# A change to a kernel

A Trainium2 kernel in raw Bass. Each change is traced through the code before it is run; then its result is given, and at the end why.

## The inputs

From the reference program:

~~~python
kernel_name = 'mk_xattn_ffn_d1_seqx_r8_5c5219'
~~~

The reference program's inputs, by name, type and shape:

~~~text
x: float32 [1, 1024, 128]
ctx_1024: float32 [1, 6404, 128]
mask_BxS2_bf1: bool [1, 6404]
L0_xattn_Wq: float32 [128, 1024]
L0_xattn_Wk: float32 [128, 256]
L0_xattn_Wv: float32 [128, 256]
L0_xattn_Wo: float32 [1024, 128]
L0_xattn_rel_pos_bias: float32 [16, 384]
L0_ffn_weight: float32 [128, 128]
L0_ffn_aux_weight1: float32 [128, 128]
L0_ffn_aux_weight2: float32 [128, 128]
L0_ffn_bias: float32 [128]
~~~

## The kernel

This version passes the check below.

~~~python
from contextlib import ExitStack
import concourse.bass as bass
from concourse import mybir
ALU = mybir.AluOpType
ACT = mybir.ActivationFunctionType
AX = mybir.AxisListType
F32 = mybir.dt.float32
F32R = mybir.dt.float32r
BF16 = mybir.dt.bfloat16
U8 = mybir.dt.uint8
P = 128
ROWS = 1024
KEYS = 6404
DM = 128
HEADS = 16
GROUPS = 4
REP = HEADS // GROUPS
D = 64
CLIP = 383
CHUNK = 512
CHUNKS = -(-KEYS // CHUNK)
KEYS_PAD = CHUNKS * CHUNK
PAD_TILES = KEYS_PAD // 128 - KEYS // 128
TILES = -(-KEYS // P)
UNIT = 512
HALVES = ROWS // UNIT
BLOCKS = UNIT // P
VCOLS = 3 * D + 1
VLO = 2 * D + 1
ONES = 2 * D
MASKED = -1.0e9
PEN = float(2 ** 30)
ROW_NEGMAX_HI, ROW_PEN, ROW_NEGMAX_LO = 64, 65, 96
EPS = 1e-5
PIECE = 1024
PIECES = -(-KEYS // PIECE)
PIECE_TILES = PIECE // P
SEEKS = BLOCKS * PIECES
TABLE = 2 * PIECE + UNIT - P
S_BUFS = 4
LAG = 2
def piece_width(c):
    return min(PIECE, KEYS - c * PIECE)
def biased_piece(half, c):
    return c == 0 or (c == 1 and half == 0)
def biased_tile(half, t):
    low = t * P + half * UNIT
    return low + P - 1 + UNIT - 1 > ROWS - 1 - CLIP and low < ROWS - 1 + CLIP
BAND = [[t for t in range(TILES) if biased_tile(u, t)] for u in range(HALVES)]
BAND_PER_HEAD = sum(map(len, BAND))
ADDS = [BLOCKS * sum(biased_piece(u, c) for c in range(PIECES)) for u in range(HALVES)]
COPIES = [SEEKS - n for n in ADDS]
FOLDS = BLOCKS * (PIECES - 1)
SEEK_STEP = [k * 39 // SEEKS for k in range(SEEKS)]
SEEK_AT = {}
for _k, _s in enumerate(SEEK_STEP):
    SEEK_AT.setdefault(_s, []).append(_k)
FOLD_STEP, SPLIT_STEP, ROWMAX_STEP = 40, 44, 47
def attention(nc, ins, out):
    outer = ExitStack()
    with outer:
        def dram(name, shape, dt):
            return nc.dram_tensor(name, shape, dt, kind="Internal").ap()
        k_scr = dram("k_scr", [GROUPS, P, KEYS_PAD], F32)
        q_scr = dram("q_scr", [HEADS, P, ROWS], F32)
        v_scr = dram("v_scr", [GROUPS, P, KEYS_PAD // P * VCOLS], BF16)
        mask_scr = dram("mask_scr", [1, KEYS_PAD], F32)
        project(nc, ins, k_scr, q_scr, v_scr, mask_scr)
        attn = outer.enter_context(nc.sbuf_tensor("attn", [P, ROWS // P, HEADS * D], F32))
        attend(nc, ins, k_scr, q_scr, v_scr, attn)
        finish(nc, ins, attn, out)
def layer_norm(dve, act, x, xc, sq, st, s_dve, s_act, base_dve, base_act, factor, role):
    mean, var, sd, rs = (st[:, i, :] for i in range(4))
    wide = x.shape
    if role == "act":
        act.wait_ge(s_dve, base_dve + 6)
        act.activation(sd, var, ACT.Sqrt).then_inc(s_act, 1)
        return
    dve.tensor_reduce(mean, x, AX.X, ALU.add).then_inc(s_dve, 1)
    dve.wait_ge(s_dve, base_dve + 1)
    dve.tensor_scalar(mean, mean, -1.0 / DM, None, ALU.mult).then_inc(s_dve, 1)
    dve.wait_ge(s_dve, base_dve + 2)
    dve.tensor_tensor(xc, x, mean.unsqueeze(2).to_broadcast(wide), ALU.add).then_inc(s_dve, 1)
    dve.wait_ge(s_dve, base_dve + 3)
    dve.tensor_tensor(sq, xc, xc, ALU.mult).then_inc(s_dve, 1)
    dve.wait_ge(s_dve, base_dve + 4)
    dve.tensor_reduce(var, sq, AX.X, ALU.add).then_inc(s_dve, 1)
    dve.wait_ge(s_dve, base_dve + 5)
    dve.tensor_scalar(var, var, 1.0 / DM, EPS, ALU.mult, ALU.add).then_inc(s_dve, 1)
    dve.wait_ge(s_act, base_act + 1)
    dve.reciprocal(rs, sd).then_inc(s_dve, 1)
    dve.wait_ge(s_dve, base_dve + 7)
    dve.tensor_scalar(rs, rs, factor, None, ALU.mult).then_inc(s_dve, 1)
    dve.wait_ge(s_dve, base_dve + 8)
    dve.tensor_tensor(xc, xc, rs.unsqueeze(2).to_broadcast(wide), ALU.mult).then_inc(s_dve, 1)
def project(nc, ins, k_scr, q_scr, v_scr, mask_scr):
    with ExitStack() as ctx:
        def sb(name, shape, dt):
            return ctx.enter_context(nc.sbuf_tensor(name, shape, dt))
        def sem(name):
            return ctx.enter_context(nc.semaphore(name))
        x = sb("x", [P, ROWS // P, DM], F32)
        xc = sb("xc", [P, ROWS // P, DM], F32)
        sq = sb("sq", [P, ROWS // P, DM], F32)
        st = sb("st", [P, 4, ROWS // P], F32)
        xT = sb("xT", [DM, ROWS], F32)
        ident = sb("ident", [P, P], F32)
        wk = sb("wk", [DM, GROUPS, 2, P], F32)
        wv = sb("wv", [DM, GROUPS * D], F32)
        wq = sb("wq", [DM, 2, 2, 2, P], F32)
        cos_q = sb("cos_q", [P, ROWS], F32)
        sin_q = sb("sin_q", [P, ROWS], F32)
        valid = sb("valid", [P, PAD_TILES], F32)
        ctxT = sb("ctxT", [DM, 2, CHUNK], F32)
        cos_k = sb("cos_k", [P, 2, CHUNK], F32)
        sin_k = sb("sin_k", [P, 2, CHUNK], F32)
        maskf = sb("maskf", [P, 2, CHUNK], F32)
        t_cos = sb("t_cos", [P, 2, CHUNK], F32)
        t_sin = sb("t_sin", [P, 2, CHUNK], F32)
        rot = sb("rot", [P, 4, CHUNK], F32)
        parts = sb("parts", [P, 4, CHUNK], F32R)
        vst = sb("vst", [P, 2, GROUPS, 4, VCOLS], BF16)
        vrest = sb("vrest", [P, 2, GROUPS, D], F32)
        plain_ps = ctx.enter_context(nc.psum_tensor("plain_ps", [P, 2, 512], F32))
        swap_ps = ctx.enter_context(nc.psum_tensor("swap_ps", [P, 2, 512], F32))
        v_ps = ctx.enter_context(nc.psum_tensor("v_ps", [P, 2, 512], F32))
        x_ps = ctx.enter_context(nc.psum_tensor("x_ps", [P, 2, 4, P], F32))
        s_x = sem("p_x")
        s_const = sem("p_const")
        s_chunk = [sem("p_chunk0"), sem("p_chunk1")]
        s_wq = [sem("p_wq0"), sem("p_wq1")]
        s_ln = sem("p_ln")
        s_sqrt = sem("p_sqrt")
        s_xT = sem("p_xT")
        s_xTs = sem("p_xTs")
        s_maskf = sem("p_maskf")
        s_masked = sem("p_masked")
        s_proj = sem("p_proj")
        s_terms = sem("p_terms")
        s_rot = sem("p_rot")
        s_hi = sem("p_hi")
        s_lo = sem("p_lo")
        s_out = sem("p_out")
        s_v = sem("p_v")
        s_vh = sem("p_vh")
        s_vr = sem("p_vr")
        s_vm = sem("p_vm")
        s_vl = sem("p_vl")
        s_ones = sem("p_ones")
        s_vout = sem("p_vout")
        v_dst = v_scr.rearrange("g p (t n) -> p g (t n)", n=VCOLS)
        def load_chunk(sp, c, b, used):
            cols = bass.ds(c * CHUNK, CHUNK)
            if used is not None:
                sp.wait_ge(s_v, 4 * (used + 1))
                sp.wait_ge(s_terms, 4 * (used + 1))
            sp.dma_start(ctxT[:, b, :], ins["ctxT"][:, cols]).then_inc(s_chunk[b], 16)
            for half in range(2):
                rows = slice(half * D, (half + 1) * D)
                sp.dma_start(cos_k[rows, b, :], ins["cos_k"][:, cols]).then_inc(s_chunk[b], 16)
                sp.dma_start(sin_k[rows, b, :], ins["sin_k"][:, cols]).then_inc(s_chunk[b], 16)
            sp.dma_start(maskf[:, b, :], mask_scr[:, cols].to_broadcast([P, CHUNK])
                         ).then_inc(s_chunk[b], 16)
        def store_keys(sp, c, b):
            for g in range(GROUPS):
                sp.wait_ge(s_lo, 4 * c + g + 1)
                sp.dma_start(k_scr[g, :, bass.ds(c * CHUNK, CHUNK)], parts[:, g, :].bitcast(F32)
                             ).then_inc(s_out, 16)
            sp.wait_ge(s_vl, 4 * (c + 1))
            sp.wait_ge(s_ones, 2 if c is CHUNKS - 1 else 1)
            sp.dma_start(v_dst[:, :, bass.ds(c * 4 * VCOLS, 4 * VCOLS)],
                         vst[:, b].rearrange("p g t n -> p g (t n)")).then_inc(s_vout, 16)
        def load_wq(sp, pair, b, used):
            if used:
                sp.wait_ge(s_proj, 4 * CHUNKS + 4 * (pair - 1))
            sp.dma_start(wq[:, b], ins["wq"][:, bass.ds(pair * 2, 2)]).then_inc(s_wq[b], 16)
        def store_queries(sp, pair):
            for i in range(4):
                sp.wait_ge(s_lo, 4 * (CHUNKS + pair) + i + 1)
                sp.dma_start(q_scr[pair * 2 + i // 2, :, (i % 2) * UNIT:(i % 2 + 1) * UNIT],
                             parts[:, i, :].bitcast(F32)).then_inc(s_out, 16)
        pairs = CHUNKS // 2
        block = ctx.enter_context(nc.Block())
        @block.sync
        def _(sp):
            sp.dma_start(wk[:, :, :, :], ins["wk"]).then_inc(s_const, 16)
            sp.wait_ge(s_maskf, 16)
            load_chunk(sp, 0, 0, None)
            sp.dma_start(x[:, :, :], ins["x"]).then_inc(s_x, 16)
            sp.dma_start(ident[:, :], ins["ident"]).then_inc(s_x, 16)
            sp.dma_start(wv[:, :], ins["wv"]).then_inc(s_const, 16)
            sp.dma_start(valid[:, :], ins["valid"]).then_inc(s_const, 16)
            for half in range(2):
                rows = slice(half * D, (half + 1) * D)
                sp.dma_start(cos_q[rows, :], ins["cos_q"]).then_inc(s_const, 16)
                sp.dma_start(sin_q[rows, :], ins["sin_q"]).then_inc(s_const, 16)
            load_chunk(sp, 1, 1, None)
            load_wq(sp, 0, 0, False)
            load_wq(sp, 1, 1, False)
            with sp.Fori(0, pairs - 1) as i:
                for b in range(2):
                    store_keys(sp, i * 2 + b, b)
                    load_chunk(sp, i * 2 + b + 2, b, i * 2 + b)
            store_keys(sp, CHUNKS - 3, 0)
            load_chunk(sp, CHUNKS - 1, 0, CHUNKS - 3)
            store_keys(sp, CHUNKS - 2, 1)
            store_keys(sp, CHUNKS - 1, 0)
            with sp.Fori(0, HEADS // 4 - 1) as i:
                for b in range(2):
                    store_queries(sp, i * 2 + b)
                    load_wq(sp, i * 2 + b + 2, b, True)
            store_queries(sp, HEADS // 2 - 2)
            store_queries(sp, HEADS // 2 - 1)
            sp.wait_ge(s_out, 16 * 4 * (CHUNKS + HEADS // 2))
            sp.wait_ge(s_vout, 16 * CHUNKS)
        def free_after(n4, i, sem_, eng):
            eng.wait_ge(sem_, n4 + max(i - 1, 0))
        def through_chunks(eng, chunk):
            with eng.Fori(0, pairs) as i:
                chunk(i * 2, 0, i)
                chunk(i * 2 + 1, 1, i)
            chunk(CHUNKS - 1, 0, pairs)
        def through_pairs(eng, pair):
            with eng.Fori(0, HEADS // 4) as i:
                pair(i * 2, 0, i)
                pair(i * 2 + 1, 1, i)
        @block.tensor
        def _(pe):
            def project_item(n4, i, w_plain, w_swap, rhs):
                free_after(n4, i, s_terms, pe)
                pe.matmul(plain_ps[:, i % 2, :], w_plain, rhs, start=True, stop=True)
                pe.matmul(swap_ps[:, i % 2, :], w_swap, rhs, start=True, stop=True).then_inc(s_proj, 1)
            def chunk(c, b, i):
                pe.wait_ge(s_chunk[b], 96 * (i + 1))
                for g in range(GROUPS):
                    project_item(c * 4, g, wk[:, g, 0, :], wk[:, g, 1, :], ctxT[:, b, :])
                for t in range(4):
                    free_after(c * 4, t, s_vl, pe)
                    pe.matmul(v_ps[:, t % 2, 0:GROUPS * D], ctxT[:, b, t * P:(t + 1) * P], wv[:, :],
                              start=True, stop=True).then_inc(s_v, 1)
            def pair(p, b, i):
                pe.wait_ge(s_wq[b], 16 * (i + 1))
                for k in range(4):
                    u = k % 2
                    project_item(p * 4 + 4 * CHUNKS, k, wq[:, b, k // 2, 0, :], wq[:, b, k // 2, 1, :],
                                 xT[:, u * UNIT:(u + 1) * UNIT])
            pe.wait_ge(s_const, 16 * 7)
            pe.wait_ge(s_x, 32)
            pe.wait_ge(s_ln, 9)
            for r in range(ROWS // P):
                pe.transpose(x_ps[:, r // 4, r % 4, :], xc[:, r, :], ident[:, :]).then_inc(s_xT, 1)
            through_chunks(pe, chunk)
            pe.wait_ge(s_xTs, 2)
            through_pairs(pe, pair)
        @block.vector
        def _(dve):
            def terms(n4, i, cos, sin):
                n = n4 + i + 1
                dve.wait_ge(s_proj, n)
                free_after(n4, i, s_rot, dve)
                dve.tensor_tensor(t_cos[:, i % 2, :], plain_ps[:, i % 2, :], cos, ALU.mult)
                dve.tensor_tensor(t_sin[:, i % 2, :], swap_ps[:, i % 2, :], sin, ALU.mult
                                  ).then_inc(s_terms, 1)
            def low(n4, i):
                dve.wait_ge(s_hi, n4 + i + 1)
                dve.tensor_tensor(parts[D:P, i, :], rot[D:P, i, :], parts[D:P, i, :].bitcast(F32),
                                  ALU.subtract).then_inc(s_lo, 1)
            def chunk(c, b, i):
                dve.wait_ge(s_masked, c + 1)
                for g in range(GROUPS):
                    terms(c * 4, g, cos_k[:, b, :], sin_k[:, b, :])
                    if g:
                        low(c * 4, g - 1)
                low(c * 4, GROUPS - 1)
                for t in range(4):
                    v = v_ps[:, t % 2, 0:GROUPS * D].rearrange("p (g n) -> p g n", g=GROUPS)
                    dve.wait_ge(s_vh, c * 4 + t + 1)
                    dve.tensor_tensor(vrest[:, t % 2], v, vst[:, b, :, t, 0:D], ALU.subtract
                                      ).then_inc(s_vr, 1)
                    dve.wait_ge(s_vm, c * 4 + t + 1)
                    dve.tensor_tensor(vst[:, b, :, t, VLO:VCOLS], vrest[:, t % 2], vst[:, b, :, t, D:2 * D],
                                      ALU.subtract).then_inc(s_vl, 1)
            def pair(p, b, i):
                for k in range(4):
                    u = k % 2
                    cols = slice(u * UNIT, (u + 1) * UNIT)
                    terms(p * 4 + 4 * CHUNKS, k, cos_q[:, cols], sin_q[:, cols])
                    if k:
                        low(p * 4 + 4 * CHUNKS, k - 1)
                low(p * 4 + 4 * CHUNKS, 3)
            dve.wait_ge(s_x, 32)
            layer_norm(dve, None, x[:, :, :], xc[:, :, :], sq[:, :, :], st, s_ln, s_sqrt, 0, 0,
                       float(D) ** -0.5, "dve")
            for half in range(2):
                dve.wait_ge(s_xT, 4 * (half + 1))
                dve.tensor_copy(xT[:, half * UNIT:(half + 1) * UNIT].rearrange("p (r n) -> p r n", r=4),
                                x_ps[:, half]).then_inc(s_xTs, 1)
            dve.wait_ge(s_const, 16 * 7)
            through_chunks(dve, chunk)
            through_pairs(dve, pair)
        @block.scalar
        def _(act):
            def high(n4, i):
                act.wait_ge(s_rot, n4 + i + 1)
                act.wait_ge(s_out, n4 * 16)
                act.activation(parts[:, i, :], rot[:, i, :], ACT.Copy).then_inc(s_hi, 1)
            def chunk(c, b, i):
                for g in range(GROUPS):
                    high(c * 4, g)
                act.wait_ge(s_vout, i * 32)
                for t in range(4):
                    v = v_ps[:, t % 2, 0:GROUPS * D].rearrange("p (g n) -> p g n", g=GROUPS)
                    act.wait_ge(s_v, c * 4 + t + 1)
                    act.activation(vst[:, b, :, t, 0:D], v, ACT.Copy).then_inc(s_vh, 1)
                    act.wait_ge(s_vr, c * 4 + t + 1)
                    act.activation(vst[:, b, :, t, D:2 * D], vrest[:, t % 2], ACT.Copy).then_inc(s_vm, 1)
            def pair(p, b, i):
                for k in range(4):
                    high(p * 4 + 4 * CHUNKS, k)
            layer_norm(None, act, x[:, :, :], xc[:, :, :], sq[:, :, :], st, s_ln, s_sqrt, 0, 0, 1.0, "act")
            through_chunks(act, chunk)
            through_pairs(act, pair)
        @block.gpsimd
        def _(pool):
            def rotate(n4, i):
                pool.wait_ge(s_terms, n4 + i + 1)
                pool.wait_ge(s_lo, n4)
                pool.tensor_tensor(rot[:, i, :], t_cos[:, i % 2, :], t_sin[:, i % 2, :], ALU.add
                                   ).then_inc(s_rot, 1)
            def chunk(c, b, i):
                pool.wait_ge(s_chunk[b], 96 * (i + 1))
                pool.tensor_tensor(cos_k[:, b, :], cos_k[:, b, :], maskf[:, b, :], ALU.mult)
                pool.tensor_tensor(sin_k[:, b, :], sin_k[:, b, :], maskf[:, b, :], ALU.mult
                                   ).then_inc(s_masked, 1)
                if c is CHUNKS - 1:
                    pool.wait_ge(s_vout, 16 * (CHUNKS - 2))
                    for g in range(GROUPS):
                        mm = pool.tensor_copy(vst[:, b, g, 4 - PAD_TILES:4, ONES], valid[:, :])
                    mm.then_inc(s_ones, 1)
                for g in range(GROUPS):
                    rotate(c * 4, g)
            def pair(p, b, i):
                for k in range(4):
                    rotate(p * 4 + 4 * CHUNKS, k)
            pool.dma_start(mask_scr, ins["mask_row"]).then_inc(s_maskf, 16)
            pool.memset(vst[:, :, :, :, ONES], 1.0).then_inc(s_ones, 1)
            pool.wait_ge(s_const, 16 * 7)
            through_chunks(pool, chunk)
            through_pairs(pool, pair)
def attend(nc, ins, k_scr, q_scr, v_scr, attn):
    with ExitStack() as ctx:
        def sb(name, shape, dt):
            return ctx.enter_context(nc.sbuf_tensor(name, shape, dt))
        def sem(name):
            return ctx.enter_context(nc.semaphore(name))
        kcols = TILES * P
        k_hilo = sb("k_hilo", [P, kcols], F32R)
        k_high = sb("k_high", [P, kcols], F32R)
        values = sb("values", [P, TILES, VCOLS], BF16)
        table = sb("table", [P, 2, TABLE], F32)
        q_hihi = sb("q_hihi", [P, HALVES, UNIT], F32R)
        q_low = sb("q_low", [P, HALVES, UNIT], F32R)
        q_seek = sb("q_seek", [P, HALVES, UNIT], F32R)
        prob = sb("prob", [P, S_BUFS, UNIT], F32)
        prob_lo = sb("prob_lo", [P, S_BUFS, UNIT], BF16)
        seen = sb("seen", [P, 2, PIECE], BF16)
        best = sb("best", [P, BLOCKS, PIECE], BF16)
        negmax = sb("negmax", [P, 4, BLOCKS], F32)
        negmax_r = sb("negmax_r", [P, 2, BLOCKS], F32R)
        diag = sb("diag", [P, 2, BLOCKS, P], F32R)
        pick = sb("pick", [P, 2, P], F32R)
        ident = sb("aident", [P, P], F32)
        row_const = sb("row_const", [P, 3], F32)
        pick_f = sb("pick_f", [P, 2, P], F32)
        mask_row = sb("mask_row", [P, kcols], U8)
        mask_col = sb("mask_col", [P, TILES], U8)
        keep = sb("keep", [P, TILES], F32)
        drop = sb("drop", [P, TILES], F32)
        last_bias = sb("last_bias", [P, HEADS], F32)
        far = sb("far", [P, HALVES, TILES], F32)
        far_one = sb("far_one", [P, HALVES], F32)
        o_sb = sb("o_sb", [P, HALVES, BLOCKS, VCOLS], F32)
        o_sum = sb("o_sum", [P, HALVES, BLOCKS, D], F32)
        rden = sb("rden", [P, HALVES, BLOCKS], F32)
        s_ps = ctx.enter_context(nc.psum_tensor("s_ps", [P, S_BUFS, 512], F32))
        a_ps = ctx.enter_context(nc.psum_tensor("a_ps", [P, 2, 512], F32))
        o_ps = ctx.enter_context(nc.psum_tensor("o_ps", [P, 2, 512], F32))
        s_c = sem("a_c")
        s_set = sem("a_set")
        s_k = [sem(f"a_k{c}") for c in range(PIECES)]
        s_val = [sem(f"a_val{c}") for c in range(PIECES)]
        s_qs = [sem("a_qs0"), sem("a_qs1")]
        s_q = [sem("a_q0"), sem("a_q1")]
        s_far = sem("a_far")
        s_tab = sem("a_tab")
        s_seek = sem("a_seek")
        s_add = sem("a_add")
        s_copy = sem("a_copy")
        s_best = sem("a_best")
        s_fold = sem("a_fold")
        s_diag = sem("a_diag")
        s_row = sem("a_row")
        s_max = sem("a_max")
        s_sc = sem("a_sc")
        s_band = sem("a_band")
        s_exp = sem("a_exp")
        s_lo = sem("a_lo")
        s_pv = sem("a_pv")
        s_o = sem("a_o")
        s_rden = sem("a_rden")
        s_osum = sem("a_osum")
        STEPS = HALVES * TILES
        FOLD_STEPS = 8
        prob_hi = prob[:, :, :].bitcast(BF16).rearrange("p s (n two) -> p s n two", two=2)
        def half_of(s):
            return s // TILES, s % TILES
        block = ctx.enter_context(nc.Block())
        @block.sync
        def _(sp):
            def load_keys(g, before):
                for c in range(PIECES):
                    lo, hi = c * PIECE_TILES, min((c + 1) * PIECE_TILES, TILES)
                    if before is not None:
                        sp.wait_ge(s_sc, before + hi)
                    cols = slice(lo * P, hi * P)
                    sp.dma_start(k_high[0:D, cols].bitcast(F32), k_scr[g, 0:D, cols]).then_inc(s_k[c], 16)
                    sp.dma_start(k_hilo[:, cols].bitcast(F32), k_scr[g, :, cols]).then_inc(s_k[c], 16)
                    if before is not None:
                        sp.wait_ge(s_pv, before + hi)
                    sp.dma_start(values[:, lo:hi, :],
                                 v_scr[g, :, lo * VCOLS:hi * VCOLS].rearrange("p (t n) -> p t n", n=VCOLS)
                                 ).then_inc(s_val[c], 16)
            def load_seek(h, u):
                sp.dma_start(q_seek[0:D, u, :].bitcast(F32), q_scr[h, 0:D, u * UNIT:(u + 1) * UNIT]
                             ).then_inc(s_qs[u], 16)
            def load_query(h, u):
                cols = slice(u * UNIT, (u + 1) * UNIT)
                sp.dma_start(q_hihi[0:D, u, :].bitcast(F32), q_scr[h, 0:D, cols]).then_inc(s_q[u], 16)
                sp.dma_start(q_hihi[D:P, u, :].bitcast(F32), q_scr[h, 0:D, cols]).then_inc(s_q[u], 16)
                sp.dma_start(q_low[0:D, u, :].bitcast(F32), q_scr[h, D:P, cols]).then_inc(s_q[u], 16)
            def load_table(h, b):
                sp.dma_start(table[:, b, :], ins["bias_rows"](h)).then_inc(s_tab, 16)
            def load_head(h, new_group):
                sp.wait_ge(s_seek, (h * 2 - 1) * SEEKS)
                load_seek(h, 0)
                sp.wait_ge(s_pv, (h - 1) * STEPS)
                load_table(h, h % 2)
                sp.wait_ge(s_sc, h * STEPS - TILES)
                load_query(h, 0)
                sp.wait_ge(s_seek, h * 2 * SEEKS)
                load_seek(h, 1)
                if new_group is not None:
                    load_keys(new_group, h * STEPS - TILES)
                sp.wait_ge(s_sc, h * STEPS)
                load_query(h, 1)
            sp.dma_start(mask_row[:, :],
                         ins["mask_row"][:, 0:kcols].to_broadcast([P, kcols])).then_inc(s_c, 16)
            sp.dma_start(mask_col[:, :], ins["mask_col"]).then_inc(s_c, 16)
            sp.dma_start(row_const[:, :], ins["row_const"]).then_inc(s_c, 16)
            sp.dma_start(pick_f[:, :, :], ins["pick"]).then_inc(s_c, 16)
            sp.dma_start(ident[:, :], ins["ident"]).then_inc(s_c, 16)
            sp.dma_start(last_bias[:, :], ins["last_bias"].to_broadcast([P, HEADS])).then_inc(s_c, 16)
            load_seek(0, 0)
            load_table(0, 0)
            load_keys(0, None)
            load_query(0, 0)
            load_seek(0, 1)
            load_query(0, 1)
            with sp.Fori(0, GROUPS - 1) as g:
                with sp.Fori(1, REP) as r:
                    load_head(g * REP + r, None)
                load_head(g * REP + REP, g + 1)
            with sp.Fori(HEADS - REP + 1, HEADS) as h:
                load_head(h, None)
        def through_heads(eng, search, head):
            with eng.Fori(0, GROUPS) as g:
                search(g * REP)
                with eng.Fori(0, REP - 1) as r:
                    head(g * REP + r, True)
                head(g * REP + (REP - 1), False)
        def searches(h, s, more):
            u, j = half_of(s)
            if u == 0:
                return h, 1, j
            return (h + 1, 0, j) if more else None
        def seek_free(eng, h, u, k):
            if k == 0:
                eng.wait_ge(s_max, h * 2 + u)
                return
            adds = sum(biased_piece(u, i % PIECES) for i in range(k))
            copies = k - adds
            if biased_piece(u, (k - 1) % PIECES):
                eng.wait_ge(s_add, h * sum(ADDS) + u * ADDS[0] + adds)
            else:
                eng.wait_ge(s_copy, h * sum(COPIES) + u * COPIES[0] + copies)
        @block.tensor
        def _(pe):
            def seek(h, u, j, first):
                for k in SEEK_AT.get(j, []):
                    r, c = divmod(k, PIECES)
                    if k == 0:
                        pe.wait_ge(s_qs[u], (h + 1) * 16)
                    if first is not None and r == 0:
                        pe.wait_ge(s_k[c], first * 32)
                    seek_free(pe, h, u, k)
                    width = piece_width(c)
                    for a in range(0, width, 512):
                        w = min(512, width - a)
                        mm = pe.matmul(a_ps[:, a // 512, 0:w], q_seek[:, u, r * P:(r + 1) * P],
                                       k_high[:, c * PIECE + a:c * PIECE + a + w], start=True, stop=True)
                    mm.then_inc(s_seek, 1)
                if j == ROWMAX_STEP:
                    pe.wait_ge(s_diag, h * 2 + u + 1)
                    seek_free(pe, h, u, SEEKS)
                    pe.matmul(a_ps[:, 0, :], pick[:, 0, :], diag[:, 0, :, :].rearrange("p b n -> p (b n)"),
                              start=True, stop=False)
                    pe.matmul(a_ps[:, 0, :], pick[:, 1, :], diag[:, 1, :, :].rearrange("p b n -> p (b n)"),
                              start=False, stop=True).then_inc(s_row, 1)
            def scores(h, s):
                u, t = half_of(s)
                if t == 0:
                    pe.wait_ge(s_q[u], (h + 1) * 48)
                    pe.wait_ge(s_max, h * 2 + u + 1)
                if s >= S_BUFS:
                    pe.wait_ge(s_exp, h * STEPS + s - S_BUFS + 1)
                cols = slice(t * P, (t + 1) * P)
                pe.matmul(s_ps[:, s % S_BUFS, :], k_hilo[:, cols], q_hihi[:, u, :], start=True, stop=False)
                pe.matmul(s_ps[:, s % S_BUFS, :], k_high[:, cols], q_low[:, u, :], start=False, stop=True
                          ).then_inc(s_sc, 1)
            def products(h, s, group_count):
                u, t = half_of(s)
                pe.wait_ge(s_lo, h * STEPS + s + 1)
                if t == 0:
                    pe.wait_ge(s_o, h * 2 + u)
                if u == 0 and t % PIECE_TILES == 0:
                    pe.wait_ge(s_val[t // PIECE_TILES], group_count * 16)
                for r in range(BLOCKS):
                    rows = slice(r * P, (r + 1) * P)
                    acc = o_ps[:, r // 2, (r % 2) * VCOLS:(r % 2 + 1) * VCOLS]
                    pe.matmul(acc, prob_hi[:, s % S_BUFS, rows, 1], values[:, t, :],
                              start=(t == 0 and r % 2 == 0), stop=False, skip_group_check=True)
                    mm = pe.matmul(acc[:, 0:VLO], prob_lo[:, s % S_BUFS, rows], values[:, t, 0:VLO],
                                   start=False, stop=(t == TILES - 1), skip_group_check=True)
                mm.then_inc(s_pv, 1)
            pe.wait_ge(s_set, 7)
            with pe.Fori(0, GROUPS) as g:
                for j in range(TILES):
                    seek(g * REP, 0, j, g + 1)
                def head(h, more):
                    for s in range(STEPS):
                        scores(h, s)
                        nxt = searches(h, s, more)
                        if nxt:
                            seek(*nxt, None)
                        if s >= LAG:
                            products(h, s - LAG, g + 1)
                    for s in range(STEPS - LAG, STEPS):
                        products(h, s, g + 1)
                with pe.Fori(0, REP - 1) as r:
                    head(g * REP + r, True)
                head(g * REP + (REP - 1), False)
        @block.scalar
        def _(act):
            def seek(h, u, j):
                if j == 0:
                    act.wait_ge(s_far, (h * 2 + u) * 2 + 1)
                for k in SEEK_AT.get(j, []):
                    r, c = divmod(k, PIECES)
                    if biased_piece(u, c):
                        continue
                    act.wait_ge(s_seek, (h * 2 + u) * SEEKS + k + 1)
                    m = r * (PIECES - 1) + c - 1
                    act.wait_ge(s_best, (h * 2 + u) * FOLDS + max(m - 1, 0))
                    w = piece_width(c)
                    act.activation(seen[:, m % 2, 0:w], a_ps[:, :, :].rearrange("p a n -> p (a n)")[:, 0:w],
                                   ACT.Identity, bias=far_one[:, u:u + 1]).then_inc(s_copy, 1)
            def exponentials(h, s):
                u, t = half_of(s)
                if t == 0:
                    act.wait_ge(s_far, (h * 2 + u) * 2 + 2)
                if t in BAND[u]:
                    done = len(BAND[0]) * u + BAND[u].index(t) + 1
                    act.wait_ge(s_band, h * BAND_PER_HEAD + done)
                    bias = drop[:, t:t + 1]
                else:
                    act.wait_ge(s_sc, h * STEPS + s + 1)
                    bias = far[:, u, t:t + 1]
                if s >= S_BUFS:
                    act.wait_ge(s_pv, h * STEPS + s - S_BUFS + 1)
                act.activation(prob[:, s % S_BUFS, :], s_ps[:, s % S_BUFS, :], ACT.Exp, bias=bias
                               ).then_inc(s_exp, 1)
            def take_sums(h, u):
                act.wait_ge(s_pv, h * STEPS + (u + 1) * TILES)
                act.wait_ge(s_osum, (h * 2) * 3)
                act.activation(o_sb[:, u, :, :].rearrange("p (a b) n -> p a (b n)", b=2),
                               o_ps[:, :, 0:2 * VCOLS], ACT.Copy).then_inc(s_o, 1)
            def search(h):
                for j in range(TILES):
                    seek(h, 0, j)
            def head(h, more):
                for s in range(STEPS):
                    exponentials(h, s)
                    if s == TILES + LAG:
                        take_sums(h, 0)
                    nxt = searches(h, s, more)
                    if nxt:
                        seek(*nxt)
                take_sums(h, 1)
            act.wait_ge(s_set, 7)
            through_heads(act, search, head)
        @block.vector
        def _(dve):
            def add_near(h, u, k):
                r, c = divmod(k, PIECES)
                dve.wait_ge(s_seek, (h * 2 + u) * SEEKS + k + 1)
                m = r * (PIECES - 1) + c - 1
                w = piece_width(c)
                if c == 0:
                    to = best[:, r, :]
                    if k == 0:
                        dve.wait_ge(s_tab, (h + 1) * 16)
                        dve.wait_ge(s_fold, (h * 2 + u) * FOLD_STEPS)
                else:
                    to = seen[:, m % 2, :]
                    dve.wait_ge(s_best, (h * 2 + u) * FOLDS + max(m - 1, 0))
                first = c * PIECE + u * UNIT + r * P
                dve.tensor_tensor(to, a_ps[:, :, :].rearrange("p a n -> p (a n)"),
                                  table[:, bass.ds(h % 2, 1), first:first + w].rearrange("p o n -> p (o n)"),
                                  ALU.add).then_inc(s_add, 1)
            def take_best(h, u, k):
                r, c = divmod(k, PIECES)
                if c == 0:
                    return
                m = r * (PIECES - 1) + c - 1
                upto = [biased_piece(u, i % PIECES) for i in range(k + 1)]
                if upto[k]:
                    dve.wait_ge(s_add, h * sum(ADDS) + u * ADDS[0] + sum(upto))
                else:
                    dve.wait_ge(s_copy, h * sum(COPIES) + u * COPIES[0] + k + 1 - sum(upto))
                if c == 1:
                    dve.wait_ge(s_add, h * sum(ADDS) + u * ADDS[0]
                                + sum(biased_piece(u, i % PIECES) for i in range(k)))
                dve.wait_ge(s_best, (h * 2 + u) * FOLDS + m)
                w = piece_width(c)
                dve.tensor_tensor(best[:, r, 0:w], best[:, r, 0:w], seen[:, m % 2, 0:w], ALU.max
                                  ).then_inc(s_best, 1)
            def after_search(h, u, j):
                n = (h * 2 + u) * FOLD_STEPS
                if FOLD_STEP <= j < FOLD_STEP + 4:
                    i = j - FOLD_STEP
                    w = PIECE >> (i + 1)
                    if i == 0:
                        dve.wait_ge(s_best, (h * 2 + u + 1) * FOLDS)
                        dve.wait_ge(s_fold, n)
                    else:
                        dve.wait_ge(s_fold, n + i)
                    dve.tensor_tensor(best[:, :, 0:w], best[:, :, 0:w], best[:, :, w:2 * w], ALU.max
                                      ).then_inc(s_fold, 1)
                if j == SPLIT_STEP:
                    dve.wait_ge(s_fold, n + 4)
                    dve.tensor_reduce(negmax[:, 0, :], best[:, :, 0:64], AX.X, ALU.max).then_inc(s_fold, 1)
                    dve.wait_ge(s_fold, n + 5)
                    dve.tensor_scalar(negmax[:, 1, :], negmax[:, 0, :], -1.0, -MASKED, ALU.mult, ALU.min
                                      ).then_inc(s_fold, 1)
                    dve.wait_ge(s_fold, n + 6)
                    dve.tensor_copy(negmax_r[:, 0, :], negmax[:, 1, :]).then_inc(s_fold, 1)
                    dve.wait_ge(s_fold, n + 7)
                    dve.tensor_tensor(negmax_r[:, 1, :], negmax[:, 1, :], negmax_r[:, 0, :].bitcast(F32),
                                      ALU.subtract).then_inc(s_fold, 1)
                if j == SPLIT_STEP + 1:
                    dve.wait_ge(s_fold, n + 8)
                    dve.wait_ge(s_row, h * 2 + u)
                    for i in range(2):
                        mm = dve.tensor_tensor(
                            diag[:, i, :, :], ident[:, :].unsqueeze(1).to_broadcast([P, BLOCKS, P]),
                            negmax_r[:, i, :].bitcast(F32).unsqueeze(2).to_broadcast([P, BLOCKS, P]), ALU.mult)
                    mm.then_inc(s_diag, 1)
                if j == ROWMAX_STEP + 1:
                    dve.wait_ge(s_row, h * 2 + u + 1)
                    dve.tensor_copy(q_low[D:P, u, :], a_ps[D:P, 0, :]).then_inc(s_max, 1)
            def set_far(h, u):
                n = (h * 2 + u) * 2
                dve.wait_ge(s_far, n)
                dve.tensor_copy(far_one[:, u:u + 1], last_bias[:, bass.ds(h, 1)]).then_inc(s_far, 1)
                dve.wait_ge(s_far, n + 1)
                dve.scalar_tensor_tensor(out=far[:, u, :], in0=keep[:, :], scalar=far_one[:, u:u + 1],
                                         in1=drop[:, :], op0=ALU.mult, op1=ALU.add).then_inc(s_far, 1)
            def seek(h, u, j):
                if j == 0:
                    set_far(h, u)
                for k in SEEK_AT.get(j - 1, []):
                    take_best(h, u, k)
                for k in SEEK_AT.get(j, []):
                    if biased_piece(u, k % PIECES):
                        add_near(h, u, k)
                after_search(h, u, j)
            def near_bias(h, s):
                u, t = half_of(s)
                if t in BAND[u]:
                    dve.wait_ge(s_sc, h * STEPS + s + 1)
                    first = t * P + u * UNIT
                    dve.scalar_tensor_tensor(
                        out=s_ps[:, s % S_BUFS, :],
                        in0=table[:, bass.ds(h % 2, 1), first:first + UNIT].rearrange("p o n -> p (o n)"),
                        scalar=keep[:, t:t + 1], in1=s_ps[:, s % S_BUFS, :], op0=ALU.mult, op1=ALU.add
                    ).then_inc(s_band, 1)
            def low_part(h, s):
                dve.wait_ge(s_exp, h * STEPS + s + 1)
                dve.tensor_tensor(prob_lo[:, s % S_BUFS, :], prob[:, s % S_BUFS, :],
                                  prob_hi[:, s % S_BUFS, :, 1], ALU.subtract).then_inc(s_lo, 1)
            def invert(h, u):
                dve.wait_ge(s_o, h * 2 + u + 1)
                dve.wait_ge(s_osum, h * 6)
                dve.reciprocal(rden[:, u, :], o_sb[:, u, :, ONES]).then_inc(s_rden, 1)
            def search(h):
                for j in range(TILES):
                    seek(h, 0, j)
            def head(h, more):
                for s in range(STEPS):
                    near_bias(h, s)
                    if s:
                        low_part(h, s - 1)
                    if s == TILES + LAG + 2:
                        invert(h, 0)
                    nxt = searches(h, s, more)
                    if nxt:
                        seek(*nxt)
                low_part(h, STEPS - 1)
                invert(h, 1)
            dve.wait_ge(s_c, 16 * 6)
            dve.tensor_scalar(k_high[D:P, :], mask_row[D:P, :], row_const[D:P, 0:1], row_const[D:P, 1:2],
                              ALU.mult, ALU.add).then_inc(s_set, 1)
            dve.memset(prob[:, :, :], 0.0).then_inc(s_set, 1)
            dve.wait_ge(s_set, 2)
            for u in range(HALVES):
                dve.tensor_scalar(q_seek[D:P, u, :], prob[D:P, u, :], row_const[D:P, 2:3], None,
                                  ALU.add).then_inc(s_set, 1)
            dve.tensor_copy(pick[:, :, :], pick_f[:, :, :]).then_inc(s_set, 1)
            dve.tensor_copy(keep[:, :], mask_col[:, :]).then_inc(s_set, 1)
            dve.wait_ge(s_set, 6)
            dve.tensor_scalar(drop[:, :], keep[:, :], -MASKED, MASKED, ALU.mult, ALU.add).then_inc(s_set, 1)
            dve.wait_ge(s_set, 7)
            through_heads(dve, search, head)
        @block.gpsimd
        def _(pool):
            with pool.Fori(0, HEADS) as h:
                for u in range(HALVES):
                    n = h * 6 + u * 3
                    pool.wait_ge(s_o, h * 2 + u + 1)
                    pool.tensor_tensor(o_sum[:, u], o_sb[:, u, :, 0:D], o_sb[:, u, :, D:2 * D], ALU.add
                                       ).then_inc(s_osum, 1)
                    pool.wait_ge(s_osum, n + 1)
                    pool.tensor_tensor(o_sum[:, u], o_sum[:, u], o_sb[:, u, :, VLO:VCOLS], ALU.add
                                       ).then_inc(s_osum, 1)
                    pool.wait_ge(s_osum, n + 2)
                    pool.wait_ge(s_rden, h * 2 + u + 1)
                    pool.tensor_tensor(attn[:, u * BLOCKS:(u + 1) * BLOCKS, bass.ds(h * D, D)], o_sum[:, u],
                                       rden[:, u, :].unsqueeze(2).to_broadcast([P, BLOCKS, D]), ALU.mult
                                       ).then_inc(s_osum, 1)
def finish(nc, ins, attn, out):
    with ExitStack() as ctx:
        def sb(name, shape, dt):
            return ctx.enter_context(nc.sbuf_tensor(name, shape, dt))
        def sem(name):
            return ctx.enter_context(nc.semaphore(name))
        NB = ROWS // P
        NE = HEADS * D // P
        x = sb("fx", [P, NB, DM], F32)
        x1 = sb("x1", [P, NB, DM], F32)
        xc = sb("fxc", [P, NB, DM], F32)
        sq = sb("fsq", [P, NB, DM], F32)
        st = sb("fst", [P, 4, NB], F32)
        res = sb("res", [P, NB, DM], F32)
        ident = sb("fident", [P, P], F32)
        wo = sb("wo", [P, NE, DM], F32)
        w = sb("w", [DM, 3, DM], F32)
        bias = sb("bias", [DM, 1], F32)
        attnT = sb("attnT", [P, 2, ROWS], F32)
        hT = sb("hT", [DM, 5, ROWS], F32)
        tr = ctx.enter_context(nc.psum_tensor("tr", [P, 4, 512], F32))
        acc = ctx.enter_context(nc.psum_tensor("acc", [P, 2, 512], F32))
        s_in = sem("f_in")
        s_tr = sem("f_tr")
        s_ev = sem("f_ev")
        s_ev2 = sem("f_ev2")
        s_acc = sem("f_acc")
        s_t = sem("f_t")
        s_y = sem("f_y")
        s_mm = sem("f_mm")
        s_ln = sem("f_ln")
        s_sqrt = sem("f_sqrt")
        s_x1 = sem("f_x1")
        s_res = sem("f_res")
        s_out = sem("f_out")
        block = ctx.enter_context(nc.Block())
        def tr_bank(i):
            return tr[:, i % 4, :]
        @block.sync
        def _(sp):
            sp.dma_start(ident[:, :], ins["ident"]).then_inc(s_in, 16)
            sp.dma_start(wo[:, :, :], ins["wo"]).then_inc(s_in, 16)
            sp.dma_start(x[:, :, :], ins["x"]).then_inc(s_in, 16)
            sp.dma_start(w[:, :, :], ins["w"]).then_inc(s_in, 16)
            sp.dma_start(bias[:, :], ins["bias"]).then_inc(s_in, 16)
            for half in range(2):
                sp.wait_ge(s_res, half + 1)
                sp.dma_start(out[:, half * 4:(half + 1) * 4, :], res[:, half * 4:(half + 1) * 4, :]
                             ).then_inc(s_out, 16)
            sp.wait_ge(s_out, 32)
        @block.tensor
        def _(pe):
            pe.wait_ge(s_in, 80)
            for e in range(NE + 1):
                if e < NE:
                    for half in range(2):
                        if e >= 2:
                            pe.wait_ge(s_ev if half == 0 else s_ev2, e - 1)
                        for q in range(4):
                            mm = pe.transpose(tr[:, (2 * e + half) % 4, q * P:(q + 1) * P],
                                              attn[:, half * 4 + q, e * P:(e + 1) * P], ident[:, :])
                        mm.then_inc(s_tr, 1)
                if e >= 1:
                    pe.wait_ge(s_ev, e)
                    pe.wait_ge(s_ev2, e)
                    for half in range(2):
                        mm = pe.matmul(acc[:, half, :], wo[:, e - 1, :],
                                       attnT[:, (e - 1) % 2, half * 512:(half + 1) * 512],
                                       start=(e == 1), stop=(e == NE))
                    mm.then_inc(s_acc, 1)
            for half in range(2):
                pe.wait_ge(s_t, half + 1)
                for q in range(4):
                    mm = pe.transpose(tr[:, half, q * P:(q + 1) * P],
                                      hT[:, 0, (half * 4 + q) * P:(half * 4 + q + 1) * P], ident[:, :])
                mm.then_inc(s_tr, 1)
            pe.wait_ge(s_ln, 9)
            for half in range(2):
                for q in range(4):
                    mm = pe.transpose(tr[:, 2 + half, q * P:(q + 1) * P], xc[:, half * 4 + q, :], ident[:, :])
                mm.then_inc(s_tr, 1)
            for i in range(3):
                for half in range(2):
                    pe.wait_ge(s_t, 2 + 2 * i + half + 1)
                    pe.matmul(acc[:, half, :], w[:, i, :], hT[:, 1 + i, half * 512:(half + 1) * 512],
                              start=True, stop=True).then_inc(s_mm, 1)
            for half in range(2):
                pe.wait_ge(s_y, half + 1)
                for q in range(4):
                    mm = pe.transpose(tr[:, half, q * P:(q + 1) * P],
                                      hT[:, 4, (half * 4 + q) * P:(half * 4 + q + 1) * P], ident[:, :])
                mm.then_inc(s_tr, 1)
        @block.vector
        def _(dve):
            dve.wait_ge(s_in, 80)
            for e in range(NE):
                dve.wait_ge(s_tr, 2 * e + 1)
                if e >= 2:
                    dve.wait_ge(s_acc, e - 1)
                dve.tensor_copy(attnT[:, e % 2, 0:512], tr[:, (2 * e) % 4, :]).then_inc(s_ev, 1)
            for half in range(2):
                dve.wait_ge(s_acc, NE)
                dve.tensor_copy(hT[:, 0, half * 512:(half + 1) * 512], acc[:, half, :]).then_inc(s_t, 1)
            for half in range(2):
                dve.wait_ge(s_tr, 2 * NE + half + 1)
                rows = slice(half * 4, half * 4 + 4)
                dve.tensor_tensor(x1[:, rows, :], tr[:, half, :].rearrange("p (q n) -> p q n", q=4), x[:, rows, :],
                                  ALU.add).then_inc(s_x1, 1)
            dve.wait_ge(s_x1, 2)
            layer_norm(dve, None, x1[:, :, :], xc[:, :, :], sq[:, :, :], st, s_ln, s_sqrt, 0, 0, 1.0, "dve")
            for half in range(2):
                dve.wait_ge(s_tr, 2 * NE + 2 + half + 1)
                dve.tensor_copy(hT[:, 1, half * 512:(half + 1) * 512], tr[:, 2 + half, :]).then_inc(s_t, 1)
            for i in range(2):
                for half in range(2):
                    dve.wait_ge(s_mm, 2 * i + half + 1)
                    dve.tensor_copy(hT[:, 2 + i, half * 512:(half + 1) * 512], acc[:, half, :]).then_inc(s_t, 1)
            for half in range(2):
                dve.wait_ge(s_tr, 2 * NE + 4 + half + 1)
                rows = slice(half * 4, half * 4 + 4)
                dve.tensor_tensor(res[:, rows, :], tr[:, half, :].rearrange("p (q n) -> p q n", q=4),
                                  x1[:, rows, :], ALU.add).then_inc(s_res, 1)
        @block.scalar
        def _(act):
            for e in range(NE):
                act.wait_ge(s_tr, 2 * e + 2)
                if e >= 2:
                    act.wait_ge(s_acc, e - 1)
                act.copy(attnT[:, e % 2, 512:1024], tr[:, (2 * e + 1) % 4, :]).then_inc(s_ev2, 1)
            layer_norm(None, act, x1[:, :, :], xc[:, :, :], sq[:, :, :], st, s_ln, s_sqrt, 0, 0, 1.0, "act")
            for half in range(2):
                act.wait_ge(s_mm, 4 + half + 1)
                act.activation(hT[:, 4, half * 512:(half + 1) * 512], acc[:, half, :], ACT.Tanh,
                               bias=bias[:, 0:1]).then_inc(s_y, 1)
def build(nc, aps):
    ins = dict(aps)
    ext = aps["bias_ext"]
    def bias_rows(h):
        row = ext[bass.ds(h, 1), 0:TABLE]
        return overlapped(row)
    def overlapped(row):
        return bass.AP(row.tensor, row.offset, [[1, P], [1, TABLE]])
    ins["bias_rows"] = bias_rows
    attention(nc, ins, aps["out"])
def kernel(x, ctx_1024, mask_BxS2_bf1, L0_xattn_Wq, L0_xattn_Wk, L0_xattn_Wv, L0_xattn_Wo,
           L0_xattn_rel_pos_bias, L0_ffn_weight, L0_ffn_aux_weight1, L0_ffn_aux_weight2, L0_ffn_bias):
    import numpy as np
    import concourse.bacc as bacc
    from concourse.bass_utils import run_bass_kernel_spmd
    f32 = np.float32
    xr = np.asarray(x)[0, ::-1].reshape(ROWS // P, P, DM).transpose(1, 0, 2)
    ctxT = np.zeros((DM, KEYS_PAD), f32)
    ctxT[:, :KEYS] = np.asarray(ctx_1024)[0].T
    mask = np.zeros((KEYS_PAD,), bool)
    mask[:KEYS] = np.asarray(mask_BxS2_bf1)[0]
    mask_col = mask.reshape(-1, P).T[:, :TILES]
    expo = (np.arange(0, D, 2, dtype=f32) / f32(D)).astype(np.float64)
    inv = (f32(1) / (10000.0 ** expo).astype(f32)).astype(f32)
    inv = np.repeat(inv, 2)[:, None]
    sign = np.where(np.arange(D) < D // 2, -1.0, 1.0).astype(f32)[:, None]
    angle_k = (inv * np.arange(KEYS_PAD, dtype=f32)[None, :]).astype(np.float64)
    angle_q = (inv * np.arange(ROWS, dtype=f32)[None, ::-1]).astype(np.float64)
    def heads_twice(w, n):
        w = np.asarray(w).reshape(DM, n, D)
        swapped = np.concatenate([w[:, :, D // 2:], w[:, :, :D // 2]], axis=2)
        return np.stack([np.concatenate([w, w], 2), np.concatenate([swapped, swapped], 2)], axis=2)
    ext = np.abs(np.arange(TABLE + P) - (ROWS - 1)).clip(0, CLIP)
    bias_ext = np.asarray(L0_xattn_rel_pos_bias)[:, ext]
    row_const = np.zeros((P, 3), f32)
    row_const[ROW_PEN, 0], row_const[ROW_PEN, 1] = PEN, -PEN
    row_const[[ROW_NEGMAX_HI, ROW_NEGMAX_LO], 1] = 1.0
    row_const[ROW_PEN, 2] = 1.0
    pick = np.zeros((P, 2, P), f32)
    pick[:, 0, ROW_NEGMAX_HI] = 1.0
    pick[:, 1, ROW_NEGMAX_LO] = 1.0
    arrays = {
        "x": xr, "ctxT": ctxT, "mask_row": mask[None, :], "mask_col": mask_col,
        "wq": heads_twice(L0_xattn_Wq, HEADS), "wk": heads_twice(L0_xattn_Wk, GROUPS),
        "wv": np.asarray(L0_xattn_Wv),
        "wo": np.asarray(L0_xattn_Wo).reshape(-1, P, DM).transpose(1, 0, 2),
        "w": np.stack([np.asarray(a) for a in (L0_ffn_weight, L0_ffn_aux_weight1, L0_ffn_aux_weight2)], axis=1),
        "bias": np.asarray(L0_ffn_bias)[:, None],
        "bias_ext": bias_ext, "last_bias": np.asarray(L0_xattn_rel_pos_bias)[:, CLIP][None, :],
        "cos_k": np.cos(angle_k).astype(f32), "sin_k": (sign * np.sin(angle_k)).astype(f32),
        "cos_q": np.cos(angle_q).astype(f32), "sin_q": (sign * np.sin(angle_q)).astype(f32),
        "valid": (np.arange(KEYS_PAD).reshape(-1, P).T[:, -PAD_TILES:] < KEYS).astype(f32),
        "ident": np.eye(P, dtype=f32), "row_const": row_const, "pick": pick,
    }
    arrays = {"in_" + k: np.ascontiguousarray(v) for k, v in arrays.items()}
    nc = bacc.Bacc("TRN2", target_bir_lowering=False, num_devices=1)
    aps = {k[3:]: nc.dram_tensor(k, v.shape, mybir.dt.from_np(v.dtype), kind="ExternalInput").ap()
           for k, v in arrays.items()}
    aps["out"] = nc.dram_tensor("out", (P, ROWS // P, DM), F32, kind="ExternalOutput").ap()
    build(nc, aps)
    got = run_bass_kernel_spmd(nc, [arrays], core_ids=[0]).results[0]["out"]
    return np.ascontiguousarray(got.transpose(1, 0, 2).reshape(ROWS, DM)[::-1])[None]
~~~

## The check

Each version is built for the chip and then run in the instruction-level simulator with its race detector on. The run must end, and the outputs must be finite and agree with the reference within bounds. A version can fail by a data race, a semaphore race, a deadlock, NaN or inf, wrong values, a read of memory that it has not written, or a refusal by the build. The simulator fills memory that was never written with NaN and refuses most reads of bytes that still belong to an earlier tile. The race detector takes semaphore waits and drains, with what follows from them, as order. Queue order serves between TensorE's matmuls and transposes, except in the row-tile case below; on another engine it does not order a compute instruction's write after an earlier compute instruction's read, whatever the distance. It also counts as data races, when nothing orders them, two engines on one PSUM bank and 32-partition quadrant, reads included; two matmuls from different row tiles of one tiling mode into one bank and quadrant; and two Pool instructions in which different Q7 cores both read or both write the same 16 partitions, the cores being counted from each operand's start partition. A wait on an engine's compute instruction covers its earlier compute instructions. Most reads of SBUF or PSUM bytes last written under another tensor's name are refused, padding included.

## Change 1, to the kernel above

~~~diff
--- before.py
+++ after.py
@@ -537,7 +537,7 @@
                 for r in range(BLOCKS):
                     rows = slice(r * P, (r + 1) * P)
                     acc = o_ps[:, r // 2, (r % 2) * VCOLS:(r % 2 + 1) * VCOLS]
-                    pe.matmul(acc, prob_hi[:, s % S_BUFS, rows, 1], values[:, t, :],
+                    pe.matmul(acc[:, 0:VLO], prob_hi[:, s % S_BUFS, rows, 1], values[:, t, 0:VLO],
                               start=(t == 0 and r % 2 == 0), stop=False, skip_group_check=True)
                     mm = pe.matmul(acc[:, 0:VLO], prob_lo[:, s % S_BUFS, rows], values[:, t, 0:VLO],
                                    start=False, stop=(t == TILES - 1), skip_group_check=True)
~~~

### Trace

1. One hunk, in `products` of `attend`. The `prob_hi` matmul's output goes from `acc` (193 columns) to `acc[:, 0:VLO]` (129 columns), and its moving operand goes from `values[:, t, :]` to `values[:, t, 0:VLO]`. It touches `o_ps` banks 6 and 7 by declaration order, `values`, and later `o_sb`. No semaphore or wait changes.

2. Layout. D = 64, VCOLS = 193, VLO = 129, ONES = 128. In `project`, `vst[..., 0:D]` holds the bf16 high part of V, `D:2*D` the middle part, column 128 the ones, and `VLO:VCOLS` the low part, from `dve.tensor_tensor(vst[:, b, :, t, VLO:VCOLS], vrest[:, t % 2], vst[:, b, :, t, D:2 * D], ALU.subtract)`.

3. Is the new matmul legal? The output is [128, 129] fp32, the stationary operand is [128, 128] bf16, and the moving operand is [128, 129] bf16. The output is under 512 columns, starts on an fp32 element in PSUM, and its free size matches the moving operand's. The shapes agree, so there is no ground for refusal.

4. Columns written per bank, with `acc = o_ps[:, r // 2, (r % 2) * VCOLS:(r % 2 + 1) * VCOLS]`:
- r = 0: bank 0 of `o_ps`, acc 0:193, now written 0:129.
- r = 1: bank 0, acc 193:386, now written 193:322.
- r = 2 and r = 3: the same columns in bank 1.

Both matmuls now stop at VLO for t = 0, for t = 25 and for t = 50 (TILES = 51). Columns 129:193 and 322:386 of both banks get no write from either matmul.

5. Does accumulation in the written columns survive? At t = 0, r = 0, `start=True` clears the bank's written-bits, as the Trainium skill, PSUM — Partial Sum Buffer, states: bits are cleared over the whole bank and the data stays. The `prob_lo` matmul then adds on 0:129. At r = 1, `start=False` finds clear bits on 193:322 and overwrites, and later matmuls add. Those sums are formed as before.

6. Does any other writer fill the gap? `o_ps` appears only in `products` and `take_sums`. No memset or copy writes it. So the 64 low columns per block are never written under the name `o_ps`, for any head or half.

7. Who reads them? `take_sums` issues `act.activation(o_sb[...], o_ps[:, :, 0:2 * VCOLS], ACT.Copy)`, which reads columns 0:386 of both banks, including 129:193 and 322:386. The first call is h = 0, u = 0 at `s == TILES + LAG` = 53, after `act.wait_ge(s_pv, 51)`. That wait is met once `products(0, 50)` completes, so the read is ordered. It still covers bytes that `o_ps` never wrote.

8. What do those bytes hold? `project` declares four PSUM tensors of [P, 2, 512] fp32 or the same size: `plain_ps`, `swap_ps`, `v_ps` and `x_ps`, two banks each, eight in all. `attend` declares `s_ps` (4 banks), `a_ps` (2) and `o_ps` (2), again all eight. So `o_ps` must lie over banks that `project` used. The allocator's lines are not printed.
- In declaration order `o_ps` falls on `x_ps`, which `pe.transpose(x_ps[:, r // 4, r % 4, :], ...)` fills for r = 0..7, all 512 columns of both banks.
- With both allocated from the other end the pairing is the same.
- On `plain_ps` or `swap_ps`, all 512 columns were written too.
- On `v_ps`, only `0:GROUPS * D` = 0:256 was written, which includes 129:193.

In every placement, columns 129:193 were last written under another tensor's name, and the check refuses such a read.

9. If the read were let through, the pool line `pool.tensor_tensor(o_sum[:, u], o_sum[:, u], o_sb[:, u, :, VLO:VCOLS], ALU.add)` would add those bytes to the numerator. They would be stale normalised x values, giving wrong output, or NaN where never written. The term left out on purpose, `prob_hi` times V-low, is about 2^-16 relative and would hardly matter by itself.

10. Races and counts. `mm.then_inc(s_pv, 1)` stays on the second matmul, so `s_pv` still reaches 102 per head. The skill's TensorE: Matmul & The Clock Gate page states that matmuls complete in program order, so the increment covers the first matmul. The waits on `s_o`, `s_val` and `s_lo` are untouched, and the changed footprints only shrink. No new race or deadlock arises.

11. Weighing. The stale read in step 7 happens on every schedule, at the first `take_sums`, before any output depends on it. NaN or wrong values would come only afterwards. The forecast is a refused read of `o_ps` columns that still hold another tensor's data.

Verdict before the run: it reads memory that it has not written, or goes out of bounds (chance of passing: 2 in 100).

### Result

The version read memory that it had not written, or went out of bounds.

~~~text
RuntimeError: Attempt to read data for psum tensor o_ps (id: 7) accessed memory that's potentially conflicting with
  - x_ps (line 127, 
~~~

## Trying a fix

Steps 7 and 8 found this fault: the message's refused read of `o_ps` is the copy in `take_sums`, and its `x_ps` is the declaration-order placement there. The message is cut after line 127. Packing sums and copy at VLO, and dropping the low add, removes every unwritten column.

~~~diff
--- before.py
+++ after.py
@@ -380,5 +380,5 @@
         far = sb("far", [P, HALVES, TILES], F32)
         far_one = sb("far_one", [P, HALVES], F32)
-        o_sb = sb("o_sb", [P, HALVES, BLOCKS, VCOLS], F32)
+        o_sb = sb("o_sb", [P, HALVES, BLOCKS, VLO], F32)
         o_sum = sb("o_sum", [P, HALVES, BLOCKS, D], F32)
         rden = sb("rden", [P, HALVES, BLOCKS], F32)
@@ -537,5 +537,5 @@
                 for r in range(BLOCKS):
                     rows = slice(r * P, (r + 1) * P)
-                    acc = o_ps[:, r // 2, (r % 2) * VCOLS:(r % 2 + 1) * VCOLS]
+                    acc = o_ps[:, r // 2, (r % 2) * VLO:(r % 2 + 1) * VLO]
                     pe.matmul(acc[:, 0:VLO], prob_hi[:, s % S_BUFS, rows, 1], values[:, t, 0:VLO],
                               start=(t == 0 and r % 2 == 0), stop=False, skip_group_check=True)
@@ -592,7 +592,7 @@
             def take_sums(h, u):
                 act.wait_ge(s_pv, h * STEPS + (u + 1) * TILES)
-                act.wait_ge(s_osum, (h * 2) * 3)
+                act.wait_ge(s_osum, (h * 2) * 2)
                 act.activation(o_sb[:, u, :, :].rearrange("p (a b) n -> p a (b n)", b=2),
-                               o_ps[:, :, 0:2 * VCOLS], ACT.Copy).then_inc(s_o, 1)
+                               o_ps[:, :, 0:2 * VLO], ACT.Copy).then_inc(s_o, 1)
             def search(h):
                 for j in range(TILES):
@@ -711,5 +711,5 @@
             def invert(h, u):
                 dve.wait_ge(s_o, h * 2 + u + 1)
-                dve.wait_ge(s_osum, h * 6)
+                dve.wait_ge(s_osum, h * 4)
                 dve.reciprocal(rden[:, u, :], o_sb[:, u, :, ONES]).then_inc(s_rden, 1)
             def search(h):
@@ -746,12 +746,9 @@
             with pool.Fori(0, HEADS) as h:
                 for u in range(HALVES):
-                    n = h * 6 + u * 3
+                    n = h * 4 + u * 2
                     pool.wait_ge(s_o, h * 2 + u + 1)
                     pool.tensor_tensor(o_sum[:, u], o_sb[:, u, :, 0:D], o_sb[:, u, :, D:2 * D], ALU.add
                                        ).then_inc(s_osum, 1)
                     pool.wait_ge(s_osum, n + 1)
-                    pool.tensor_tensor(o_sum[:, u], o_sum[:, u], o_sb[:, u, :, VLO:VCOLS], ALU.add
-                                       ).then_inc(s_osum, 1)
-                    pool.wait_ge(s_osum, n + 2)
                     pool.wait_ge(s_rden, h * 2 + u + 1)
                     pool.tensor_tensor(attn[:, u * BLOCKS:(u + 1) * BLOCKS, bass.ds(h * D, D)], o_sum[:, u],
~~~

The matmuls now write columns 0:258 of each `o_ps` bank, and `take_sums` copies exactly those. Column ONES = 128 still holds the denominator. `s_osum` rises twice per half, so four per head, and its three kinds of wait follow: h * 4 on Activation and Vector, n + 1 on Pool. The last multiply still precedes the next head's overwrite. The remaining risk is precision without the product of `prob_hi` and V-low, about 2^-16 relative, which the bounds should bear. Chance of passing: 91 in 100.

The patched version passed the check.

The run confirms that the sums fit the bounds without the product of `prob_hi` and V-low; the patched version was not run on a chip. The patch cures the fault: `take_sums` reads only columns that the matmuls wrote. It keeps the whole change and gives up that small term. V-low is still built in `vst` and loaded into `values`, unread. Another place to mend (not run) was the range in `take_sums`, with the VCOLS spacing kept; the low add would have to go there too, since `o_sb[:, u, :, VLO:VCOLS]` would no longer be written.

## Why change 1 failed

The check's rule decides: most reads of SBUF or PSUM bytes last written under another tensor's name are refused, and the copy in `take_sums` is one of them. Before the change, `pe.matmul(acc, prob_hi[...], values[:, t, :], ...)` wrote all VCOLS columns of each block, so the copy in `take_sums` found every column written.

A chip would be harmed too (not run). The Trainium skill, PSUM — Partial Sum Buffer, states that a group's first matmul clears written-bits and leaves data, so the stale values would reach `o_sum`.

The trace in hindsight. Steps 6 to 8 decided it, and they hold. Step 1's "banks 6 and 7" and step 8's placement rested on allocator lines that are not printed. The message settles the pairing, though the part that is printed gives no bank numbers. It also settles step 9's doubt: the read was refused, so the stale add into `o_sum` was not run. Step 9's estimate that the omitted term would hardly matter fits the patched version, which passed without it.

To carry over. When a change narrows a matmul's output columns, list the PSUM columns still written and compare them with the full range of the copy that evacuates the tensor. Any column in that range without a writer holds whatever the bank held before: an earlier tensor's data, or NaN in the simulator where nothing was ever written.
